# A change to a kernel

A Trainium2 kernel in raw Bass. Each change is traced through the code before it is run; then its result is given, and at the end why.

## The inputs

From the reference program:

~~~python
kernel_name = 'mk_xattn_seq_d2_seqx_r8_e36e69'
~~~

The reference program's inputs, by name, type and shape:

~~~text
x: float32 [64, 128, 128]
ctx_1024: float32 [64, 77, 128]
mask_Bx1xSxS2_fk0: float32 [64, 1, 128, 77]
L0_xattn_Wq: float32 [128, 128]
L0_xattn_bq: float32 [128]
L0_xattn_Wk: float32 [128, 128]
L0_xattn_bk: float32 [128]
L0_xattn_Wv: float32 [128, 128]
L0_xattn_bv: float32 [128]
L0_xattn_Wo: float32 [128, 128]
L0_xattn_bo: float32 [128]
L0_xattn_gamma: float32 [128]
L0_xattn_beta: float32 [128]
L1_xattn_attn_norm_w: float32 [128]
L1_xattn_to_qkv_w: float32 [128, 3072]
L1_xattn_to_out_w: float32 [1024, 128]
L1_xattn_persist_mem: float32 [16, 16, 64]
L1_xattn_mem_pool_norm_w: float32 [128]
L1_xattn_to_mem_tokens_w: float32 [128, 128]
L1_xattn_ff_norm_w: float32 [128]
L1_xattn_ff_w1: float32 [128, 682]
L1_xattn_ff_b1: float32 [682]
L1_xattn_ff_w2: float32 [341, 128]
L1_xattn_ff_b2: float32 [128]
~~~

## The kernel

This version passes the check below. Parts that the changes do not touch are left out, as marked.

~~~python
from contextlib import ExitStack
from functools import partial
import numpy as np
import concourse.bass as bass
from concourse import mybir
ALU = mybir.AluOpType
ACT = mybir.ActivationFunctionType
F32 = mybir.dt.float32
BF16 = mybir.dt.bfloat16
F32R = mybir.dt.float32r
AX_X = mybir.AxisListType.X
B, S, D = 64, 128, 128
S2 = 77
H = 16
HD0 = D // H
GROUP = 4
DH = 64
INNER = H * DH
PAIRS = H // 2
SEG = 64
NSEG = S // SEG
NPM, NM = 16, 16
PRE = 1 + NPM
VROW = HD0 * GROUP + HD0
KEYS = SEG + PRE
VW = DH + 1
DFF = 341
FCH = 3
FROWS = [128, 128, DFF - 256]
LN_EPS, RMS_EPS = 1e-5, 1.1920929e-07
CLAMP = 50.0
BANK = 512
NEG = -1e30
CHUNKS = 4
QK = ("q0", "k0", "q1", "k1")
def banks(ctx, nc, psum, stage, first_bank, n_banks, tasks, same_bank=()):
    names = [t[0] for t in tasks]
    steps_on = [n > 0 and name not in same_bank for n, name in enumerate(names)]
    place = [sum(steps_on[:n + 1]) % n_banks for n in range(len(names))]
    fills = [ctx.enter_context(nc.semaphore(f"{stage}_bank{first_bank + n}_filled")) for n in range(n_banks)]
    def in_bank_of(task):
        n = names.index(task)
        users = [m for m in range(len(names)) if place[m] == place[n]]
        return users, users.index(n)
    def at(task):
        return psum[:, first_bank + place[names.index(task)], :]
    def fill(task):
        return fills[place[names.index(task)]]
    def is_filled(task, seq):
        users, position = in_bank_of(task)
        return fill(task), seq * len(users) + (position + 1)
    def is_free(task, seq):
        users, position = in_bank_of(task)
        _, read, k, per_seq = tasks[users[position - 1]]
        if position > 0:
            return read, seq * per_seq + k
        return read, 0 if first(seq) else seq * per_seq + (k - per_seq)
    return at, fill, is_filled, is_free
def steps(semaphore, *names):
    return semaphore, lambda name, seq: seq * len(names) + (names.index(name) + 1)
def wait(eng, signal_count):
    signal, count = signal_count
    if not (isinstance(count, int) and count <= 0):
        eng.wait_ge(signal, count)
def passed(eng, signal):
    eng.sem_inc(signal, 1)
def first(seq):
    return isinstance(seq, int) and seq == 0
def build(nc, seq_pack, mask_t, ctx_in, cross_pack, cols_pack, rows_pack, to_qkv_w, to_out_w, persist_mem, to_mem_tokens_w, ff_w1, ff_w2,
          c_rope, c_tables, c_select, out):
    with ExitStack() as ctx:
        def sb(name, shape, dt=F32):
            return ctx.enter_context(nc.sbuf_tensor(name, shape, dt))
        def sem(name):
            return ctx.enter_context(nc.semaphore(name))
        psum = ctx.enter_context(nc.psum_tensor("psum", [128, 8, BANK], F32))
        memv_dram = nc.dram_tensor("memv_dram", (B, INNER), F32, kind="Internal").ap()
        cross_w = sb("cross_w", [128, 5 * D + GROUP])
        wq, wk, wv, wo, ident = (cross_w[:, D * n:D * (n + 1)] for n in range(5))
# ... lines 80 to 86 left out
        BQ, BK, BV, NW, PW, FW = range(6)
# ... lines 88 to 96 left out
        shift_b = sb("shift_b", [128, S], BF16)
        seq_in = sb("seq_in", [128, S + S2 + D])
        xT, ctxT, x_sb = seq_in[:, 0:S], seq_in[:, S:S + S2], seq_in[:, S + S2:]
        maskT = sb("maskT", [S2, S])
        wT = sb("wT", [S2, S])
        xb = sb("xb", [S, D])
        q0T = sb("q0T", [D, S])
        k0T = sb("k0T", [D, S2])
        kmask = sb("kmask", [D, GROUP, S2])
        v0 = sb("v0", [S2, GROUP, GROUP * VROW])
        ones0 = sb("ones0", [S2, GROUP * VROW])
        z0 = sb("z0", [S2, H, S])
        rden0 = sb("rden0", [128, S])
        c0T = sb("c0T", [D, S])
        r0 = sb("r0", [S, D])
        t0g = sb("t0g", [S, D])
        y = sb("y", [S, D])
        ysq = sb("ysq", [S, D])
        xn = sb("xn", [S, D])
        st0 = sb("st0", [S, 16])
        bn0 = sb("bn0", [S, 6])
        y_keep = sb("y_keep", [S, D])
# ... lines 119 to 124 left out
        vall = [sb(f"vall{s}", [KEYS, H * VW]) for s in range(NSEG)]
# ... lines 126 to 136 left out
        half_gate = sb("half_gate", [128, FCH, S])
        tanh_gate = sb("tanh_gate", [128, FCH, S])
# ... lines 139 to 142 left out
        HALF = (S2 + 1) // 2
# ... lines 144 to 162 left out
        zeros_step = sem("zeros_step")
        zeros_set = sem("zeros_set")
# ... lines 165 to 170 left out
        inputs_in = sem("inputs_in")
        wT_ready = sem("wT_ready")
        xb_ready = sem("xb_ready")
        k0_ready = sem("k0_ready")
        qkv0_ready = sem("qkv0_ready")
        kmask_ready = sem("kmask_ready")
        z_ready = sem("z_ready")
        clip_ready = sem("clip_ready")
        exp0_ready = sem("exp0_ready")
        c0T_ready = sem("c0T_ready")
        var0_ready, rstd0_ready = sem("var0_ready"), sem("rstd0_ready")
        ms0_ready, rms0_ready = sem("ms0_ready"), sem("rms0_ready")
        ms1_ready, rms1_ready = sem("ms1_ready"), sem("rms1_ready")
        centred_ready = sem("centred_ready")
        r_ready = sem("r_ready")
        xn_ready = sem("xn_ready")
        cross_step = sem("cross_step")
        ykeep_ready = sem("ykeep_ready")
        xnT_lo_ready = sem("xnT_lo_ready")
# ... lines 190 to 208 left out
        x1b_ready = sem("x1b_ready")
        gate_ready = sem("gate_ready")
        sT_ready = sem("sT_ready")
        tanh_step = sem("tanh_step")
        silu_ready = sem("silu_ready")
        out_ready = sem("out_ready")
        out_stored = sem("out_stored")
        cross_at, cross_fill, cross_filled, cross_free = banks(ctx, nc, psum, "cross", 0, 2, [
            ("qkv", qkv0_ready, 1, 1), *[(f"score{t}", z_ready, t + 1, 4) for t in range(4)],
            ("pv", c0T_ready, 1, 1), ("wo", r_ready, 1, 1)])
        self_at, self_fill, self_filled, self_free = banks(ctx, nc, psum, "self", 2, 4, [
            ("xnT", xnT_lo_ready, 1, 1), ("q0", rope_ready, 1, 4), ("k0", rope_ready, 2, 4), ("v0", v_ready, 1, 2),
            ("q1", rope_ready, 3, 4), ("k1", rope_ready, 4, 4),
            *[(f"{name}T", q_ready if name[0] == "q" else k_ready, int(name[1]) + 1, 2) for name in QK],
            ("v1", v_ready, 2, 2),
            *[(f"max{t}", max_ready, t + 1, 4) for t in range(4)],
            *[(f"score{t}", probs_ready, t + 1, 4) for t in range(4)],
            *[(f"pv{t}", o_ready, t + 1, 4) for t in range(4)]])
        ff_at, ff_fill, ff_filled, ff_free = banks(ctx, nc, psum, "ff", 6, 2, [
# ... lines 228 to 230 left out
        cross_steps = steps(cross_step, "rden0", "bn", "mean", "y")
# ... lines 232 to 240 left out
        CROSS_WEIGHTS_IN, WEIGHTS_IN = 16 * len(cross_loads), 16 * len(weight_loads)
        chunk = [slice(HALF * k // CHUNKS, HALF * (k + 1) // CHUNKS) for k in range(CHUNKS)]
        def columns(name):
            lo = INNER * (name[0] == "k") + BANK * int(name[1])
            return slice(lo, lo + BANK)
        block = ctx.enter_context(nc.Block())
        def pipeline(eng, body, rest_of_setup=lambda: None):
            body(0, None, None)
            rest_of_setup()
            body(1, 0, None)
            body(2, 1, 0)
            with eng.Fori(1, B - 2) as i:
                body(i + 2, i + 1, i)
            body(None, B - 1, B - 2)
            body(None, None, B - 1)
        @block.sync
        def _(sp):
            for dst, src in cross_loads:
                sp.dma_start(dst, src).then_inc(cross_w_in, 16)
            def rest_of_setup():
                sp.dma_start(wqkv[:], to_qkv_w).then_inc(wqkv_in, 16)
                for k, tokens in enumerate(chunk):
                    for half in range(2):
                        n = min(tokens.stop, S2 - HALF * half) - tokens.start
                        lo = HALF * half + tokens.start
                        sp.dma_start(ctx_all[B * half:B * (half + 1), tokens.start:tokens.start + n, :],
                                     ctx_in[:, lo:lo + n, :]).then_inc(ctx_all_in[k], 16)
                for dst, src in weight_loads:
                    sp.dma_start(dst, src).then_inc(w_in, 16)
                sp.wait_ge(zeros_set, 3)
                for s in range(NSEG):
                    sp.dma_start(vall[s][SEG + 1:KEYS, 0:H * VW].rearrange("n (h w) -> n h w", h=H)[:, :, 0:DH],
                                 persist_mem.rearrange("h n d -> n h d")).then_inc(pm_v_in, 16)
            def store(f):
                sp.wait_ge(out_ready, f + 1)
                passed(sp, sp_passed)
                sp.dma_start(out[bass.ds(f, 1), :, :].rearrange("b s d -> (b s) d"), out_sb[:]).then_inc(out_stored, 16)
            def body(c, a, f):
                if c is not None:
                    if not first(c):
                        wait(sp, cross_filled("qkv", c - 1))
                        passed(sp, sp_passed)
                    wait(sp, (xb_ready, c))
                    passed(sp, sp_passed)
                    wait(sp, (wT_ready, c))
                    passed(sp, sp_passed)
                    sp.dma_start(seq_in[:], seq_pack[bass.ds(c, 1), :, :].rearrange("b p n -> (b p) n")).then_inc(inputs_in, 16)
                    sp.dma_start(maskT[:], mask_t[bass.ds(c, 1), :, :].rearrange("b k s -> (b k) s")).then_inc(inputs_in, 16)
                if a is not None:
                    if first(a):
                        sp.wait_ge(setup_act, 4)
                        sp.dma_start(memv_dram, memv[:]).then_inc(memv_stored, 16)
                        sp.wait_ge(memv_stored, 16)
                    else:
                        wait(sp, self_filled("pv3", a - 1))
                        passed(sp, sp_passed)
                    for s in range(NSEG):
                        sp.dma_start(vall[s][SEG:SEG + 1, 0:H * VW].rearrange("n (h w) -> n h w", h=H)[:, :, 0:DH],
                                     memv_dram[bass.ds(a, 1), :].rearrange("b (h d) -> b h d", h=H)).then_inc(memv_in, 16)
                if f is not None and not first(f):
                    store(f - 1)
            pipeline(sp, body, rest_of_setup)
            store(B - 1)
            sp.wait_ge(out_stored, 16 * B)
        @block.gpsimd
        def _(pool):
            nc.gpsimd.memset(nhalf[:], -0.5).then_inc(nhalf_set, 1)
            for t in (v0, ones0, *vall, half_gate, tanh_gate):
                nc.gpsimd.memset(t[:], 0.0).then_inc(zeros_step, 1)
            pool.wait_ge(zeros_step, 6)
            nc.gpsimd.memset(ones0[:].rearrange("k (r w) -> k r w", r=GROUP)[:, :, 0:HD0], 1.0).then_inc(zeros_set, 1)
            for s in range(NSEG):
                nc.gpsimd.memset(vall[s][:, 0:H * VW].rearrange("n (h w) -> n h w", h=H)[:, :, DH:VW], 1.0).then_inc(zeros_step, 1)
            pool.wait_ge(zeros_step, 8)
            for s in range(NSEG):
                mem_col = vall[s][SEG:SEG + 1, 0:H * VW].rearrange("n (h w) -> n h w", h=H)[:, :, DH:VW]
                nc.gpsimd.memset(mem_col, float(NM)).then_inc(zeros_set, 1)
            pool.wait_ge(setup_dve, 1)
            def body(c, a, f):
                def rotated(name):
                    pool.wait_ge(rope_ready, a * 4 + (QK.index(name) + 1))
                    sl = columns(name)
                    nc.gpsimd.tensor_tensor(ra[:, sl], ra[:, sl], rb[:, sl], ALU.add).then_inc(rot_ready, 1)
                def clamped(t):
                    lim = CLAMP * float(HD0) ** 0.5
                    zt = z0[:, 4 * t:4 * t + 4, :]
                    pool.wait_ge(z_ready, c * 4 + (t + 1))
                    passed(pool, pool_passed)
                    nc.gpsimd.tensor_scalar(zt, zt, lim, -lim, ALU.min, ALU.max).then_inc(clip_ready, 1)
                if c is not None:
                    pool.wait_ge(k0_ready, c + 1)
                    nc.gpsimd.tensor_tensor(kmask[:], headmask.unsqueeze(2).broadcast_to([D, GROUP, S2]),
                                            k0T[:].unsqueeze(1).broadcast_to([D, GROUP, S2]), ALU.mult).then_inc(kmask_ready, 1)
                if f is not None:
                    pool.wait_ge(ms1_ready, f + 1)
                    nc.gpsimd.tensor_tensor(st1[:, 2:3], st1[:, 0:1], nhalf[:], ALU.pow).then_inc(rms1_ready, 1)
                if a is not None:
                    if first(a):
                        pool.wait_ge(setup_dve, 4)
                        nc.gpsimd.tensor_tensor(pool_st[:, 1:2], pool_st[:, 0:1], nhalf[0:B, :], ALU.pow).then_inc(setup_pool, 1)
                    rotated("q0")
                    rotated("k0")
                if c is not None:
                    clamped(0)
                    clamped(1)
                if a is not None:
                    rotated("q1")
                    rotated("k1")
                if c is not None:
                    clamped(2)
                    clamped(3)
                if a is not None:
                    if first(a):
                        pool.wait_ge(setup_act, 3)
                    else:
                        wait(pool, self_filled("score3", a - 1))
                    mk = memk[:, bass.ds(a, 1), :].rearrange("p b c -> p c b").unsqueeze(2).broadcast_to([128, PAIRS, NSEG, 1])
                    nc.gpsimd.tensor_copy(kall[:, :, :, SEG:SEG + 1], mk).then_inc(memk_ready, 1)
                if f is not None:
                    pool.wait_ge(gate_ready, f + 1)
                    wait(pool, (sT_ready, f))
                    nc.gpsimd.tensor_tensor(ug[:], tanh_gate[:], half_gate[:], ALU.mult).then_inc(tanh_step, 1)
                    pool.wait_ge(tanh_step, f + 1)
                    nc.gpsimd.tensor_tensor(ug[:], ug[:], half_gate[:], ALU.add).then_inc(silu_ready, 1)
                if c is not None:
                    pool.wait_ge(inputs_in, c * 32 + 32)
                    wait(pool, (xn_ready, c))
                    nc.gpsimd.tensor_tensor(xb[:], x_sb[:], bo_rep[:], ALU.add).then_inc(xb_ready, 1)
                    if first(c):
                        pool.wait_ge(wqkv_hi_ready, 1)
                        nc.gpsimd.tensor_tensor(wqkv_lo[:], wqkv[:], wqkv_hi[:].bitcast(F32), ALU.subtract).then_inc(wqkv_lo_ready, 1)
                if a is not None:
                    pool.wait_ge(xn_ready, a + 1)
                    wait(pool, (x1_ready, a))
                    passed(pool, pool_passed)
                    nc.gpsimd.tensor_scalar(y_keep[:], y[:], 1.0, 0.0, ALU.mult, ALU.add).then_inc(ykeep_ready, 1)
                if f is not None:
                    pool.wait_ge(x1_ready, f + 1)
                    wait(pool, (out_ready, f))
                    nc.gpsimd.tensor_tensor(x1b[:], x1[:], b2_rep[:], ALU.add).then_inc(x1b_ready, 1)
                if c is not None:
                    pool.wait_ge(var0_ready, c + 1)
                    nc.gpsimd.tensor_tensor(st0[:, 3:4], st0[:, 2:3], nhalf[:], ALU.pow).then_inc(rstd0_ready, 1)
                    pool.wait_ge(ms0_ready, c + 1)
                    nc.gpsimd.tensor_tensor(st0[:, 6:7], st0[:, 4:5], nhalf[:], ALU.pow).then_inc(rms0_ready, 1)
            pipeline(pool, body)
        @block.scalar
        def _(act):
            copy = lambda out, in_, **k: nc.scalar.activation(out, in_, ACT.Copy, **k)
            bank = lambda n: psum[:, n, :]
            act.wait_ge(nhalf_set, 1)
            nc.scalar.activation(table_in[:], nhalf[0:1, :], ACT.Exp)
            act.wait_ge(cross_w_in, CROSS_WEIGHTS_IN)
            act.wait_ge(setup_dve, 1)
            act.wait_ge(zeros_set, 3)
            def rest_of_setup():
                act.wait_ge(w_in, WEIGHTS_IN)
                for n in range(FCH):
                    nc.scalar.mul(half_bg[0:FROWS[n], n:n + 1], ff_bias[0:FROWS[n], 1, n:n + 1], 0.5)
            def memory_tokens():
                act.wait_ge(setup_pe, 3)
                copy(pool_nT[:], bank(6)[:, 0:B], scale=cols[:, PW:PW + 1]).then_inc(setup_act, 1)
                act.wait_ge(setup_pe, 4)
                copy(memT[:], bank(7)[:, 0:B]).then_inc(setup_act, 1)
                act.wait_ge(setup_pe, 5)
                copy(memk[:].rearrange("p b c -> p c b"), bank(6).rearrange("p (c b) -> p c b", c=PAIRS))
                copy(memv[:, 0:BANK], bank(7)[0:B, :], scale=float(NM)).then_inc(setup_act, 1)
                act.wait_ge(setup_pe, 6)
                copy(memv[:, BANK:2 * BANK], bank(6)[0:B, :], scale=float(NM))
                pk = bank(7)[:, 0:PAIRS * NPM].rearrange("p (c n) -> p c n", c=PAIRS)
                for s in range(NSEG):
                    last = copy(kall[:, :, s, SEG + 1:KEYS], pk)
                last.then_inc(setup_act, 1)
            def body(c, a, f):
                def values(t):
                    wait(act, self_filled(f"v{t}", a))
                    for s in range(NSEG):
                        dst = vall[s][0:SEG, VW * 8 * t:VW * 8 * (t + 1)].rearrange("n (h w) -> n h w", h=8)[:, :, 0:DH]
                        last = copy(dst, self_at(f"v{t}")[SEG * s:SEG * (s + 1), :].rearrange("n (h d) -> n h d", h=8))
                    last.then_inc(v_ready, 1)
                def turned(t):
                    wait(act, self_filled(f"q{t}T", a))
                    copy(qT[:, 4 * t:4 * t + 4, :].rearrange("p c i -> p (c i)"), self_at(f"q{t}T")).then_inc(q_ready, 1)
                def heads(t):
                    wait(act, ff_filled(f"oT{t}", f))
                    copy(oT[:, 4 * t:4 * t + 4, :].rearrange("p c s -> p (c s)"), ff_at(f"oT{t}")).then_inc(oT_ready, 1)
                def exp_cross(t):
                    act.wait_ge(clip_ready, c * 4 + (t + 1))
                    zt = z0[:, 4 * t:4 * t + 4, :]
                    nc.scalar.activation(zt, zt, ACT.Exp, scale=float(HD0) ** -0.5).then_inc(exp0_ready, 1)
                if a is not None:
                    wait(act, self_filled("xnT", a))
                    copy(xnT_hi[:], self_at("xnT")[:, 0:S], scale=cols[:, NW:NW + 1]).then_inc(xnT_hi_ready, 1)
                if f is not None:
                    heads(0)
                    heads(1)
                if c is not None:
                    wait(act, cross_filled("qkv", c))
                    p = cross_at("qkv")
                    wait(act, (kmask_ready, c))
                    nc.scalar.activation(k0T[:], p[:, S:S + S2], ACT.Identity, bias=cols[:, BK:BK + 1]).then_inc(k0_ready, 1)
                    nc.scalar.activation(q0T[:], p[:, 0:S], ACT.Identity, bias=cols[:, BQ:BQ + 1])
                    copy(v0[:].rearrange("k g (r w) -> k g r w", r=GROUP)[:, :, :, 0:HD0],
                         p[0:S2, 256:384].rearrange("k (g r d) -> k g r d", g=GROUP, r=GROUP)).then_inc(qkv0_ready, 1)
                if f is not None:
                    wait(act, ff_filled("hnT", f))
                    copy(hnT[:], ff_at("hnT")[:, 0:S], scale=cols[:, FW:FW + 1]).then_inc(hnT_ready, 1)
                if c is not None:
                    act.wait_ge(inputs_in, c * 32 + 32)
                    wait(act, (z_ready, c * 4))
                    copy(wT[:], maskT[:], scale=0.5, bias=0.5).then_inc(wT_ready, 1)
                if c is not None and first(c):
                    act.wait_ge(wqkv_in, 16)
                    copy(wqkv_hi[:], wqkv[:]).then_inc(wqkv_hi_ready, 1)
                if a is not None:
                    if first(a):
                        memory_tokens()
                    values(0)
                if f is not None:
                    wait(act, ff_filled("gate", f))
                    for n in range(FCH):
                        m = FROWS[n]
                        for dst, function in ((tanh_gate, ACT.Tanh), (half_gate, ACT.Identity)):
                            last = nc.scalar.activation(dst[0:m, n, :], ff_at("gate")[0:m, S * n:S * (n + 1)], function,
                                                        scale=0.5, bias=half_bg[0:m, n:n + 1])
                    last.then_inc(gate_ready, 1)
                if a is not None:
                    turned(0)
                if c is not None:
                    exp_cross(0)
                    for t in range(1, 4):
                        exp_cross(t)
                if a is not None:
                    turned(1)
                    values(1)
                    act.wait_ge(shift_filled, a + 1)
                    copy(shift_b[0:2 * H, :], shift_at[0:2 * H, :]).then_inc(shift_ready, 1)
                    for t in range(4):
                        wait(act, self_filled(f"score{t}", a))
                        nc.scalar.activation(probs[:, 4 * t:4 * t + 4, :].rearrange("k n i -> k (n i)"),
                                             self_at(f"score{t}")[0:KEYS, :], ACT.Exp, scale=float(DH) ** -0.5).then_inc(probs_ready, 1)
            pipeline(act, body, rest_of_setup)
        @block.vector
        def _(dve):
            V = nc.vector
            def then(ins, steps_of, name, seq):
                semaphore, done = steps_of
                ins.then_inc(semaphore, 1)
                wait(dve, (semaphore, done(name, seq)))
            dve.wait_ge(cross_w_in, CROSS_WEIGHTS_IN)
            dve.wait_ge(setup_pe, 1)
            V.tensor_tensor(bo_rep[:], psum[:, 2, 256:256 + D], bo_rep[:], ALU.add).then_inc(setup_dve, 1)
            dve.wait_ge(zeros_set, 3)
            V.memset(ctx_all[B:2 * B, S2 - HALF:HALF, :], 0.0).then_inc(ctx_sums_step, 1)
            dve.wait_ge(ctx_sums_step, 1)
            def sum_tokens(k):
                dve.wait_ge(ctx_all_in[k], 32)
                V.reduce_sum(ctx_sums[:, k, :], ctx_all[:, chunk[k], :].rearrange("p s d -> p d s"), AX_X).then_inc(ctx_sums_step, 1)
            sum_tokens(0)
            sum_tokens(1)
            def rest_of_setup():
                sum_tokens(3)
                dve.wait_ge(ctx_sums_step, CHUNKS + 1)
                V.reduce_sum(ctx_sums[:, CHUNKS, :], ctx_sums[:, 0:CHUNKS, :].rearrange("p s d -> p d s"), AX_X).then_inc(setup_dve, 1)
                dve.wait_ge(w_in, WEIGHTS_IN)
            def context_means():
                dve.wait_ge(setup_pe, 2)
                V.tensor_scalar(pool_n[:, 0, :], psum[0:B, 7, 0:D], 1.0 / S2, None, ALU.mult).then_inc(setup_dve, 1)
                dve.wait_ge(setup_dve, 3)
                V.tensor_tensor_reduce(out=pool_n[:, 1, :], in0=pool_n[:, 0, :], in1=pool_n[:, 0, :], scale=1.0 / D, scalar=RMS_EPS,
                                       op0=ALU.mult, op1=ALU.add, accum_out=pool_st[:, 0:1]).then_inc(setup_dve, 1)
            def normalised_means():
                dve.wait_ge(setup_pool, 1)
                V.tensor_scalar(pool_n[:, 2, :], pool_n[:, 0, :], pool_st[:, 1:2], None, ALU.mult).then_inc(setup_dve, 1)
            def cast_tables():
                V.tensor_copy(ident_b[:], ident[:])
                V.tensor_copy(causal_b[:], stage2[:, 0:SEG])
                V.tensor_copy(shift_b[:], stage2[:, 2 * SEG:2 * SEG + S])
                V.tensor_copy(select_b[:].rearrange("p n k -> p (n k)"), stage[:]).then_inc(consts_cast, 1)
            def body(c, a, f):
                def rotary(name):
                    wait(dve, self_filled(name, a))
                    sl = columns(name)
                    p = self_at(name).rearrange("n (h d) -> n h d", h=8)
                    V.tensor_tensor(ra[:, sl].rearrange("n (h d) -> n h d", h=8), p,
                                    rope[:, 0, :].unsqueeze(1).broadcast_to([S, 8, DH]), ALU.mult)
                    p = self_at(name).rearrange("n (h e t) -> n h e t", h=8, t=2)[:, :, :, ::-1]
                    V.tensor_tensor(rb[:, sl].rearrange("n (h e t) -> n h e t", h=8, t=2), p,
                                    rope[:, 1, :].rearrange("n (e t) -> n e t", t=2).unsqueeze(1).broadcast_to([S, 8, DH // 2, 2]),
                                    ALU.mult).then_inc(rope_ready, 1)
                def masked(t):
                    wait(dve, cross_filled(f"score{t}", c))
                    V.tensor_tensor(z0[:, 4 * t:4 * t + 4, :], cross_at(f"score{t}")[0:S2, :].rearrange("k (h q) -> k h q", h=4),
                                    wT[:].unsqueeze(1).broadcast_to([S2, 4, S]), ALU.mult).then_inc(z_ready, 1)
                def context_sums():
                    wait(dve, cross_filled("pv", c))
                    V.reciprocal(rden0[:], cross_at("pv")[:, S:2 * S]).then_inc(cross_step, 1)
                def context():
                    wait(dve, (cross_step, cross_steps[1]("rden0", c)))
                    V.tensor_tensor(c0T[:], cross_at("pv")[:, 0:S], rden0[:], ALU.mult).then_inc(c0T_ready, 1)
                def normalised(t):
                    wait(dve, self_filled(f"pv{t}", a))
                    p = self_at(f"pv{t}")[:, 0:4 * VW].rearrange("n (h w) -> n h w", h=4)
                    then(V.reciprocal(rden1[:, 4 * t:4 * t + 4].unsqueeze(2), p[:, :, DH:VW]), self_steps, f"rden{t}", a)
                    V.tensor_tensor(o[:].rearrange("i (f n h) d -> i f h n d", f=2, h=2)[:, t // 2, t % 2, :, :], p[:, :, 0:DH],
                                    rden1[:, 4 * t:4 * t + 4].unsqueeze(2).broadcast_to([S, 4, DH]), ALU.mult).then_inc(o_ready, 1)
                if a is not None:
                    dve.wait_ge(xnT_hi_ready, a + 1)
                    V.scalar_tensor_tensor(out=xnT_lo[:], in0=self_at("xnT")[:, 0:S], scalar=cols[:, NW:NW + 1],
                                           in1=xnT_hi[:].bitcast(F32), op0=ALU.mult, op1=ALU.subtract).then_inc(xnT_lo_ready, 1)
                    rotary("q0")
                    if first(a):
# ... lines 553 to 565 left out
                if f is not None:
                    if not first(f):
                        wait(dve, ff_filled("hnT", f - 1))
                    dve.wait_ge(rms1_ready, f + 1)
                    V.tensor_scalar(hn[:], x1[:], st1[:, 2:3], None, ALU.mult).then_inc(hn_ready, 1)
                if a is not None:
                    rotary("q1")
# ... lines 573 to 577 left out
                    for t in range(4):
                        masked(t)
                    if first(c):
                        sum_tokens(2)
                if a is not None:
                    for t in range(2):
                        wait(dve, self_filled(f"k{t}T", a))
                        V.tensor_copy(kall[:, 4 * t:4 * t + 4, :, 0:SEG],
                                      self_at(f"k{t}T").rearrange("p (c s j) -> p c s j", c=4, s=NSEG)).then_inc(k_ready, 1)
                if a is not None:
                    for t in range(4):
                        wait(dve, self_filled(f"max{t}", a))
                        V.reduce_max(mx[:, 4 * t:4 * t + 4], self_at(f"max{t}")[:, 0:4 * KEYS].rearrange("i (n k) -> i n k", n=4),
                                     AX_X).then_inc(max_ready, 1)
                    dve.wait_ge(max_ready, a * 4 + 4)
                    then(V.tensor_scalar(mt[:, 0, :], mx[:], -1.0, None, ALU.mult), self_steps, "hi", a)
                    V.scalar_tensor_tensor(out=mt[:, 1, :], in0=mx[:], scalar=-1.0, in1=mt[:, 0, :],
                                           op0=ALU.mult, op1=ALU.subtract).then_inc(mt_ready, 1)
                if c is not None:
                    context_sums()
                    context()
                if f is not None:
                    wait(dve, ff_filled("lin", f))
                    dve.wait_ge(silu_ready, f + 1)
                    for n in range(FCH):
                        m = FROWS[n]
                        last = V.scalar_tensor_tensor(out=sT[0:m, n, :], in0=ff_at("lin")[0:m, S * n:S * (n + 1)],
                                                      scalar=ff_bias[0:m, 0, n:n + 1], in1=ug[0:m, n, :], op0=ALU.add, op1=ALU.mult)
                    last.then_inc(sT_ready, 1)
                if c is not None:
                    wait(dve, cross_filled("wo", c))
                    dve.wait_ge(xb_ready, c + 1)
                    V.tensor_tensor(r0[:], cross_at("wo")[:, 0:D], xb[:], ALU.add).then_inc(r_ready, 1)
                    dve.wait_ge(r_ready, c + 1)
                    then(V.bn_stats(bn0[:], r0[:]), cross_steps, "bn", c)
                    passed(dve, dve_passed)
                    then(V.bn_aggr(st0[:, 0:2], bn0[:]), cross_steps, "mean", c)
                    V.tensor_scalar(st0[:, 2:3], st0[:, 1:2], LN_EPS, None, ALU.add).then_inc(var0_ready, 1)
                    V.scalar_tensor_tensor(out=t0g[:], in0=r0[:], scalar=st0[:, 0:1], in1=ga_rep[:],
                                           op0=ALU.subtract, op1=ALU.mult).then_inc(centred_ready, 1)
                if c is not None:
                    wait(dve, (ykeep_ready, c))
# ... lines 620 to 632 left out
                if c is not None:
                    if not first(c):
                        wait(dve, self_filled("xnT", c - 1))
                    dve.wait_ge(rms0_ready, c + 1)
                    V.tensor_scalar(xn[:], y[:], st0[:, 6:7], None, ALU.mult).then_inc(xn_ready, 1)
                if a is not None:
                    normalised(1)
# ... lines 640 to 643 left out
        def _(pe):
            mm = partial(nc.tensor.matmul, start=True, stop=True, skip_group_check=True)
            bank = lambda n: psum[:, n, :]
            pe.wait_ge(cross_w_in, CROSS_WEIGHTS_IN)
            mm(bank(2)[:, 256:256 + D], cols[:, BV:BV + 1].broadcast_to([D, S]), wo[:]).then_inc(setup_pe, 1)
            def rest_of_setup():
                pe.wait_ge(w_in, WEIGHTS_IN)
                pe.wait_ge(wqkv_lo_ready, 1)
            def context_means():
                pe.wait_ge(setup_dve, 2)
                mm(bank(7)[0:B, 0:D], stage2[:, SEG:2 * SEG], ctx_sums[:, CHUNKS, :]).then_inc(setup_pe, 1)
            def memory_tokens():
                pe.wait_ge(setup_dve, 5)
                nc.tensor.transpose(bank(6)[:, 0:B], pool_n[:, 2, :], ident[0:B, 0:B]).then_inc(setup_pe, 1)
                pe.wait_ge(setup_act, 1)
                mm(bank(7)[:, 0:B], wmem[:], pool_nT[:]).then_inc(setup_pe, 1)
                pe.wait_ge(setup_act, 2)
                for n in range(PAIRS):
                    mm(bank(6)[:, B * n:B * (n + 1)], wqkv[:, INNER + 128 * n:INNER + 128 * (n + 1)], memT[:])
                mm(bank(7)[0:B, :], memT[:], wqkv[:, 2 * INNER:2 * INNER + BANK]).then_inc(setup_pe, 1)
                pe.wait_ge(setup_act, 3)
                mm(bank(6)[0:B, :], memT[:], wqkv[:, 2 * INNER + BANK:3 * INNER])
                for n in range(PAIRS):
                    last = nc.tensor.transpose(bank(7)[:, NPM * n:NPM * (n + 1)], pm_sb[:, 128 * n:128 * (n + 1)], ident[0:NPM, 0:NPM])
                last.then_inc(setup_pe, 1)
            q_upper = qT[:].bitcast(BF16).rearrange("p c (i t) -> p c i t", t=2)[:, :, :, 1]
            k_upper = kall[:].bitcast(BF16).rearrange("p c s (k t) -> p c s k t", t=2)[:, :, :, :, 1]
            def body(c, a, f):
                def project(name):
                    lo = INNER * "qkv".index(name[0]) + BANK * int(name[1])
                    wait(pe, self_free(name, a))
                    w = slice(lo, lo + BANK)
                    mm(self_at(name), xnT_hi[:], wqkv_hi[:, w], stop=False)
                    mm(self_at(name), xnT_hi[:], wqkv_lo[:, w], start=False, stop=False)
                    mm(self_at(name), xnT_lo[:], wqkv_hi[:, w], start=False).then_inc(self_fill(name), 1)
                def cross_scores(*groups):
                    for g in groups:
                        wait(pe, cross_free(f"score{g}", c))
                    for r in range(GROUP):
                        for g in groups:
                            rows = slice(32 * g, 32 * (g + 1))
                            last = mm(cross_at(f"score{g}")[0:S2, S * r:S * (r + 1)], kmask[rows, r, :], q0T[rows, :], start=r == 0)
                            if r == GROUP - 1:
                                last.then_inc(cross_fill(f"score{g}"), 1)
                def weigh_cross(*groups):
                    for r in range(GROUP):
                        window = slice(32 * r, 32 * (r + 1))
                        for g in groups:
                            mm(cross_at("pv")[32 * g:32 * (g + 1), 0:S], v0[:, g, window], z0[:, 4 * g + r, :], start=r == 0)
                        for g in groups:
                            last = mm(cross_at("pv")[32 * g:32 * (g + 1), S:2 * S], ones0[:, window], z0[:, 4 * g + r, :], start=False)
                    return last
                def turn(name):
                    wait(pe, self_free(f"{name}T", a))
                    pe.wait_ge(rot_ready, a * 4 + (QK.index(name) + 1))
                    lo = columns(name).start
                    for n in range(4):
                        last = nc.tensor.transpose(self_at(f"{name}T")[:, 128 * n:128 * (n + 1)],
                                                   ra[:, lo + 128 * n:lo + 128 * (n + 1)], ident[:])
                    last.then_inc(self_fill(f"{name}T"), 1)
                def maxima(half):
                    if half == 1:
                        wait(pe, self_free("max3", a))
                    for t in (2 * half, 2 * half + 1):
                        p = self_at(f"max{t}")[:, 0:4 * KEYS].rearrange("i (n k) -> i n k", n=4)
                        mm(p[:, :, 0:SEG], ident_b[:], causal_b[:].unsqueeze(1).broadcast_to([128, 4, SEG]), stop=False)
                    for n in range(4):
                        for h in range(2):
                            t, dims = 2 * half + h, slice(DH * h, DH * (h + 1))
                            for s in range(NSEG):
                                queries = slice(SEG * s, SEG * (s + 1))
                                last = mm(self_at(f"max{t}")[queries, KEYS * n:KEYS * (n + 1)], q_upper[dims, 4 * half + n, queries],
                                          k_upper[dims, 4 * half + n, s, :], start=False)
                            if n == 3:
                                last.then_inc(self_fill(f"max{t}"), 1)
                def scores(half):
                    wait(pe, self_free(f"score{2 * half + 1}", a))
                    for n in range(4):
                        for s in range(NSEG):
                            for h in range(2):
                                t, dims = 2 * half + h, slice(DH * h, DH * (h + 1))
                                mm(self_at(f"score{t}")[0:KEYS, S * n + SEG * s:S * n + SEG * (s + 1)], kall[dims, 4 * half + n, s, :],
                                   qT[dims, 4 * half + n, SEG * s:SEG * (s + 1)], start=n == 0 and s == 0, stop=False)
                def less_maxima(t):
                    for n in range(4):
                        last = mm(self_at(f"score{t}")[0:KEYS, S * n:S * (n + 1)], select_b[:, 4 * t + n, :], shift_b[:], start=False)
                    last.then_inc(self_fill(f"score{t}"), 1)
                def weigh(t):
                    for n in range(4):
                        for s in range(NSEG):
                            w = VW * head_of(t, n)
                            last = mm(self_at(f"pv{t}")[SEG * s:SEG * (s + 1), VW * n:VW * (n + 1)],
                                      probs[:, 4 * t + n, SEG * s:SEG * (s + 1)], vall[s][:, w:w + VW])
                    last.then_inc(self_fill(f"pv{t}"), 1)
                def turn_heads(t):
                    wait(pe, ff_free(f"oT{t}", f))
                    pe.wait_ge(o_ready, f * 4 + (2 * t + 2))
                    for n in range(4):
                        pair = 4 * t + n
                        last = nc.tensor.transpose(ff_at(f"oT{t}")[:, 128 * n:128 * (n + 1)],
                                                   o[:, 2 * pair:2 * pair + 2, :].rearrange("n h d -> n (h d)"), ident[:])
                    last.then_inc(ff_fill(f"oT{t}"), 1)
# ... lines 746 to 765 left out
                if f is not None:
                    wait(pe, ff_free("out", f))
                    for n in range(PAIRS):
                        if n % 4 == 0:
                            pe.wait_ge(oT_ready, f * 2 + (n // 4 + 1))
                        last = mm(ff_at("out")[:, 0:D], oT[:, n, :], wout[:, n, :], start=n == 0, stop=n == PAIRS - 1)
                    last.then_inc(ff_fill("out"), 1)
                if a is not None:
                    project("k0")
# ... lines 775 to 779 left out
                if f is not None:
                    wait(pe, ff_free("hnT", f))
                    pe.wait_ge(hn_ready, f + 1)
                    nc.tensor.transpose(ff_at("hnT")[:, 0:S], hn[:], ident[:]).then_inc(ff_fill("hnT"), 1)
                if c is not None:
                    pe.wait_ge(qkv0_ready, c + 1)
                    pe.wait_ge(kmask_ready, c + 1)
                    cross_scores(0, 1)
                if f is not None:
                    pe.wait_ge(hnT_ready, f + 1)
                    for name, part in (("gate", 1), ("lin", 0)):
                        wait(pe, ff_free(name, f))
                        for n in range(FCH):
                            lo = DFF * part + 128 * n
                            last = mm(ff_at(name)[0:FROWS[n], S * n:S * (n + 1)], w1[:, lo:lo + FROWS[n]], hnT[:])
                        last.then_inc(ff_fill(name), 1)
                if a is not None:
                    turn("q0")
                    turn("k0")
                if c is not None:
                    cross_scores(2, 3)
                if a is not None:
                    turn("q1")
                    project("v1")
                    turn("k1")
                if c is not None:
                    wait(pe, cross_free("pv", c))
                    pe.wait_ge(exp0_ready, c * 4 + 2)
                    weigh_cross(0, 1)
                    pe.wait_ge(exp0_ready, c * 4 + 4)
                    weigh_cross(2, 3).then_inc(cross_fill("pv"), 1)
                if a is not None:
                    if first(a):
                        pe.wait_ge(setup_act, 4)
                        pe.wait_ge(consts_cast, 1)
                    pe.wait_ge(q_ready, a * 2 + 2)
                    pe.wait_ge(k_ready, a * 2 + 2)
                    pe.wait_ge(memk_ready, a + 1)
                    maxima(0)
                    maxima(1)
                    scores(0)
                    if f is not None:
                        pe.wait_ge(gate_ready, f + 1)
                    pe.wait_ge(mt_ready, a + 1)
                    mm(shift_at[0:2 * H, :], mt[:].rearrange("i p h -> i (p h)"), ident_b[:]).then_inc(shift_filled, 1)
                    scores(1)
                    pe.wait_ge(shift_ready, a + 1)
                if c is not None:
                    pe.wait_ge(c0T_ready, c + 1)
                    mm(cross_at("wo")[:, 0:D], c0T[:], wo[:]).then_inc(cross_fill("wo"), 1)
                if a is not None:
                    for t in range(4):
                        less_maxima(t)
                if f is not None:
                    wait(pe, ff_free("down", f))
                    pe.wait_ge(sT_ready, f + 1)
                    for n in range(FCH):
                        m = FROWS[n]
                        last = mm(ff_at("down")[:, 0:D], sT[0:m, n, :], w2[0:m, n, :], start=n == 0, stop=n == FCH - 1)
                    last.then_inc(ff_fill("down"), 1)
                if a is not None:
                    if first(a):
                        pe.wait_ge(pm_v_in, 16 * NSEG)
                    pe.wait_ge(v_ready, a * 2 + 2)
                    pe.wait_ge(memv_in, a * 32 + 32)
# ... lines 845 to 853 left out
def constants():
# ... lines 855 to 862 left out
    stack = np.tile(np.eye(SEG), (2, 1)).astype(f)
    causal = np.tile(np.where(i[None, :] > i[:, None], NEG, 0.0), (2, 1)).astype(f)
    shift = np.tile(np.concatenate([np.zeros((64, SEG)), np.where(i[:, None] > i[None, :], NEG, 0.0)]), (1, NSEG)).astype(f)
# ... lines 866 to 891 left out
def kernel(**inputs):
    import concourse.bacc as bacc
    from concourse.bass_utils import run_bass_kernel_spmd
    nc = bacc.Bacc("TRN2", target_bir_lowering=False, num_devices=1)
    arrays, args = {}, []
    for n, value in enumerate(layout(inputs)):
        value = np.ascontiguousarray(value)
        arrays[f"in_{n}"] = value
        args.append(nc.dram_tensor(f"in_{n}", value.shape, mybir.dt.from_np(value.dtype), kind="ExternalInput").ap())
    out = nc.dram_tensor("out", (B, S, D), F32, kind="ExternalOutput").ap()
    build(nc, *args, out)
    return run_bass_kernel_spmd(nc, [arrays], core_ids=[0]).results[0]["out"]
~~~

## The check

Each version is built for the chip and then run in the instruction-level simulator with its race detector on. The run must end, and the outputs must be finite and agree with the reference within bounds. A version can fail by a data race, a semaphore race, a deadlock, NaN or inf, wrong values, a read of memory that it has not written, or a refusal by the build. The simulator fills memory that was never written with NaN and refuses most reads of bytes that still belong to an earlier tile.

## Change 1, to the kernel above

~~~diff
--- before.py
+++ after.py
@@ -21,7 +21,7 @@
 NSEG = S // SEG
 NPM, NM = 16, 16
 PRE = 1 + NPM
-VROW = HD0 * GROUP + HD0
+VROW = HD0 + 1
 KEYS = SEG + PRE
 VW = DH + 1
 DFF = 341
@@ -103,10 +103,10 @@
         q0T = sb("q0T", [D, S])
         k0T = sb("k0T", [D, S2])
         kmask = sb("kmask", [D, GROUP, S2])
-        v0 = sb("v0", [S2, GROUP, GROUP * VROW])
-        ones0 = sb("ones0", [S2, GROUP * VROW])
+        v0 = sb("v0", [S2, H, VROW])
         z0 = sb("z0", [S2, H, S])
-        rden0 = sb("rden0", [128, S])
+        rden0 = sb("rden0", [S, H])
+        c0 = sb("c0", [S, D])
         c0T = sb("c0T", [D, S])
         r0 = sb("r0", [S, D])
         t0g = sb("t0g", [S, D])
@@ -177,6 +177,7 @@
         z_ready = sem("z_ready")
         clip_ready = sem("clip_ready")
         exp0_ready = sem("exp0_ready")
+        c0_ready = sem("c0_ready")
         c0T_ready = sem("c0T_ready")
         var0_ready, rstd0_ready = sem("var0_ready"), sem("rstd0_ready")
         ms0_ready, rms0_ready = sem("ms0_ready"), sem("rms0_ready")
@@ -215,7 +216,7 @@
         out_stored = sem("out_stored")
         cross_at, cross_fill, cross_filled, cross_free = banks(ctx, nc, psum, "cross", 0, 2, [
             ("qkv", qkv0_ready, 1, 1), *[(f"score{t}", z_ready, t + 1, 4) for t in range(4)],
-            ("pv", c0T_ready, 1, 1), ("wo", r_ready, 1, 1)])
+            ("pv", c0_ready, 1, 1), ("c0T", c0T_ready, 1, 1), ("wo", r_ready, 1, 1)])
         self_at, self_fill, self_filled, self_free = banks(ctx, nc, psum, "self", 2, 4, [
             ("xnT", xnT_lo_ready, 1, 1), ("q0", rope_ready, 1, 4), ("k0", rope_ready, 2, 4), ("v0", v_ready, 1, 2),
             ("q1", rope_ready, 3, 4), ("k1", rope_ready, 4, 4),
@@ -305,13 +306,13 @@
         @block.gpsimd
         def _(pool):
             nc.gpsimd.memset(nhalf[:], -0.5).then_inc(nhalf_set, 1)
-            for t in (v0, ones0, *vall, half_gate, tanh_gate):
+            for t in (*vall, half_gate, tanh_gate):
                 nc.gpsimd.memset(t[:], 0.0).then_inc(zeros_step, 1)
-            pool.wait_ge(zeros_step, 6)
-            nc.gpsimd.memset(ones0[:].rearrange("k (r w) -> k r w", r=GROUP)[:, :, 0:HD0], 1.0).then_inc(zeros_set, 1)
+            nc.gpsimd.memset(v0[:], 1.0).then_inc(zeros_set, 1)
+            pool.wait_ge(zeros_step, 4)
             for s in range(NSEG):
                 nc.gpsimd.memset(vall[s][:, 0:H * VW].rearrange("n (h w) -> n h w", h=H)[:, :, DH:VW], 1.0).then_inc(zeros_step, 1)
-            pool.wait_ge(zeros_step, 8)
+            pool.wait_ge(zeros_step, 6)
             for s in range(NSEG):
                 mem_col = vall[s][SEG:SEG + 1, 0:H * VW].rearrange("n (h w) -> n h w", h=H)[:, :, DH:VW]
                 nc.gpsimd.memset(mem_col, float(NM)).then_inc(zeros_set, 1)
@@ -338,17 +339,11 @@
                     if first(a):
                         pool.wait_ge(setup_dve, 4)
                         nc.gpsimd.tensor_tensor(pool_st[:, 1:2], pool_st[:, 0:1], nhalf[0:B, :], ALU.pow).then_inc(setup_pool, 1)
-                    rotated("q0")
-                    rotated("k0")
-                if c is not None:
-                    clamped(0)
-                    clamped(1)
-                if a is not None:
-                    rotated("q1")
-                    rotated("k1")
-                if c is not None:
-                    clamped(2)
-                    clamped(3)
+                    for name in QK:
+                        rotated(name)
+                if c is not None:
+                    for t in range(4):
+                        clamped(t)
                 if a is not None:
                     if first(a):
                         pool.wait_ge(setup_act, 3)
@@ -440,8 +435,7 @@
                     wait(act, (kmask_ready, c))
                     nc.scalar.activation(k0T[:], p[:, S:S + S2], ACT.Identity, bias=cols[:, BK:BK + 1]).then_inc(k0_ready, 1)
                     nc.scalar.activation(q0T[:], p[:, 0:S], ACT.Identity, bias=cols[:, BQ:BQ + 1])
-                    copy(v0[:].rearrange("k g (r w) -> k g r w", r=GROUP)[:, :, :, 0:HD0],
-                         p[0:S2, 256:384].rearrange("k (g r d) -> k g r d", g=GROUP, r=GROUP)).then_inc(qkv0_ready, 1)
+                    copy(v0[:, :, 0:HD0], p[0:S2, 256:384].rearrange("k (h d) -> k h d", h=H)).then_inc(qkv0_ready, 1)
                 if f is not None:
                     wait(act, ff_filled("hnT", f))
                     copy(hnT[:], ff_at("hnT")[:, 0:S], scale=cols[:, FW:FW + 1]).then_inc(hnT_ready, 1)
@@ -473,6 +467,10 @@
                 if a is not None:
                     turned(1)
                     values(1)
+                if c is not None:
+                    wait(act, cross_filled("c0T", c))
+                    copy(c0T[:], cross_at("c0T")[:, 0:S]).then_inc(c0T_ready, 1)
+                if a is not None:
                     act.wait_ge(shift_filled, a + 1)
                     copy(shift_b[0:2 * H, :], shift_at[0:2 * H, :]).then_inc(shift_ready, 1)
                     for t in range(4):
@@ -532,12 +530,14 @@
                     wait(dve, cross_filled(f"score{t}", c))
                     V.tensor_tensor(z0[:, 4 * t:4 * t + 4, :], cross_at(f"score{t}")[0:S2, :].rearrange("k (h q) -> k h q", h=4),
                                     wT[:].unsqueeze(1).broadcast_to([S2, 4, S]), ALU.mult).then_inc(z_ready, 1)
-                def context_sums():
+                def context():
                     wait(dve, cross_filled("pv", c))
-                    V.reciprocal(rden0[:], cross_at("pv")[:, S:2 * S]).then_inc(cross_step, 1)
-                def context():
-                    wait(dve, (cross_step, cross_steps[1]("rden0", c)))
-                    V.tensor_tensor(c0T[:], cross_at("pv")[:, 0:S], rden0[:], ALU.mult).then_inc(c0T_ready, 1)
+                    p = cross_at("pv")[:, 0:H * VROW].rearrange("n (h w) -> n h w", h=H)
+                    then(V.reciprocal(rden0[:].unsqueeze(2), p[:, :, HD0:VROW]), cross_steps, "rden0", c)
+                    if not first(c):
+                        wait(dve, cross_filled("c0T", c - 1))
+                    V.tensor_tensor(c0[:].rearrange("n (h d) -> n h d", h=H), p[:, :, 0:HD0],
+                                    rden0[:].unsqueeze(2).broadcast_to([S, H, HD0]), ALU.mult).then_inc(c0_ready, 1)
                 def normalised(t):
                     wait(dve, self_filled(f"pv{t}", a))
                     p = self_at(f"pv{t}")[:, 0:4 * VW].rearrange("n (h w) -> n h w", h=4)
@@ -584,6 +584,8 @@
                         wait(dve, self_filled(f"k{t}T", a))
                         V.tensor_copy(kall[:, 4 * t:4 * t + 4, :, 0:SEG],
                                       self_at(f"k{t}T").rearrange("p (c s j) -> p c s j", c=4, s=NSEG)).then_inc(k_ready, 1)
+                if c is not None:
+                    context()
                 if a is not None:
                     for t in range(4):
                         wait(dve, self_filled(f"max{t}", a))
@@ -593,9 +595,6 @@
                     then(V.tensor_scalar(mt[:, 0, :], mx[:], -1.0, None, ALU.mult), self_steps, "hi", a)
                     V.scalar_tensor_tensor(out=mt[:, 1, :], in0=mx[:], scalar=-1.0, in1=mt[:, 0, :],
                                            op0=ALU.mult, op1=ALU.subtract).then_inc(mt_ready, 1)
-                if c is not None:
-                    context_sums()
-                    context()
                 if f is not None:
                     wait(dve, ff_filled("lin", f))
                     dve.wait_ge(silu_ready, f + 1)
@@ -685,13 +684,11 @@
                             last = mm(cross_at(f"score{g}")[0:S2, S * r:S * (r + 1)], kmask[rows, r, :], q0T[rows, :], start=r == 0)
                             if r == GROUP - 1:
                                 last.then_inc(cross_fill(f"score{g}"), 1)
-                def weigh_cross(*groups):
+                def weigh_cross(g):
                     for r in range(GROUP):
-                        window = slice(32 * r, 32 * (r + 1))
-                        for g in groups:
-                            mm(cross_at("pv")[32 * g:32 * (g + 1), 0:S], v0[:, g, window], z0[:, 4 * g + r, :], start=r == 0)
-                        for g in groups:
-                            last = mm(cross_at("pv")[32 * g:32 * (g + 1), S:2 * S], ones0[:, window], z0[:, 4 * g + r, :], start=False)
+                        for s in range(NSEG):
+                            h, tokens = GROUP * g + r, slice(SEG * s, SEG * (s + 1))
+                            last = mm(cross_at("pv")[tokens, VROW * h:VROW * (h + 1)], z0[:, h, tokens], v0[:, h, :])
                     return last
                 def turn(name):
                     wait(pe, self_free(f"{name}T", a))
@@ -804,10 +801,10 @@
                     turn("k1")
                 if c is not None:
                     wait(pe, cross_free("pv", c))
-                    pe.wait_ge(exp0_ready, c * 4 + 2)
-                    weigh_cross(0, 1)
-                    pe.wait_ge(exp0_ready, c * 4 + 4)
-                    weigh_cross(2, 3).then_inc(cross_fill("pv"), 1)
+                    for g in range(4):
+                        pe.wait_ge(exp0_ready, c * 4 + (g + 1))
+                        last = weigh_cross(g)
+                    last.then_inc(cross_fill("pv"), 1)
                 if a is not None:
                     if first(a):
                         pe.wait_ge(setup_act, 4)
@@ -817,6 +814,11 @@
                     pe.wait_ge(memk_ready, a + 1)
                     maxima(0)
                     maxima(1)
+                if c is not None:
+                    wait(pe, cross_free("c0T", c))
+                    pe.wait_ge(c0_ready, c + 1)
+                    nc.tensor.transpose(cross_at("c0T")[:, 0:S], c0[:], ident[:]).then_inc(cross_fill("c0T"), 1)
+                if a is not None:
                     scores(0)
                     if f is not None:
                         pe.wait_ge(gate_ready, f + 1)
~~~

### Trace

1. Hunks in order.
- `VROW` goes from 40 to `HD0 + 1` = 9.
- `v0` becomes [77, 16, 9]. `ones0` goes, `rden0` becomes [128, 16], and `c0` [128, 128] is new.
- Semaphore `c0_ready` is new.
- The cross list gains `c0T`, and `pv` is now read under `c0_ready`.
- Pool set-up: fewer zero memsets, `v0` set to 1.0, thresholds 4 and 6.
- Pool body: all four `rotated`, then all four `clamped`.
- ACT: new `v0` copy view, and a new `c0T` copy before the shift copy.
- DVE: `context_sums` and `context` merge into one `context`, moved before the maxima.
- PE: `weigh_cross(g)` with tokens on the output partitions, per-group exp waits, and a new transpose before `scores(0)`.

2. Bank placement. With no `same_bank`, `place` is a running sum mod 2: qkv 0, score0 1, score1 0, score2 1, score3 0, pv 1, c0T 0, wo 1. Bank 0 serves qkv, score1, score3, c0T, and bank 1 serves score0, score2, pv, wo. Each bank gets four fills per sequence. Fills come only from PE, one per task: `cross_fill("pv")` on the last `weigh_cross`, `cross_fill("c0T")` on the transpose, `cross_fill("wo")` on the wo matmul. `is_filled("c0T", c)` is 4c+4 and `is_filled("wo", c)` is 4c+4 on the other semaphore. Order in PE program text: score1, score3, c0T for bank 0; score0, score2, pv, wo for bank 1. The counts agree.

3. Is every bank drained before it is rewritten?
- pv: free when `z_ready` ≥ 4c+3, which is score2 read. It is waited.
- c0T: free when `z_ready` ≥ 4c+4, which is score3 read. It is waited.
- wo moved from bank 0 to bank 1 and has no `cross_free` wait. Its predecessor there is pv, read under `c0_ready` c+1. PE itself executes `pe.wait_ge(c0_ready, c + 1)` before the transpose, earlier on the same queue, and `c0_ready` sits on the last DVE read of pv. The bank is drained.
- qkv of c+1 follows c0T. The qkv lines are left out, but PE has already waited `c0T_ready` ≥ c+1 before wo, so ACT's read is over in any case.
- score0 of c+1 waits on `r_ready` ≥ c+1, the reader of wo. Each engine pair on a bank is thus ordered, as the Trainium skill's PSUM page demands for a bank and quadrant.

4. Set-up counts. `zeros_step` gets vall0, vall1, half_gate, tanh_gate = 4, then two column memsets = 6; the waits are 4 and 6. `zeros_set` gets v0 (1) and two `mem_col` memsets = 3; ACT, SP and DVE wait for 3. Could 3 be reached without v0? No: exactly three increments exist, so 3 means all of them. ACT writes `v0[:, :, 0:HD0]` only after that wait. PE reads the ones column after `qkv0_ready`, which follows ACT's wait, so column 8 is initialised and ordered; no later line overwrites it.

5. The new weighing. For g=0, r=0, s=0: h=0, stationary `z0[:, 0, 0:64]` [77, 64], moving `v0[:, 0, :]` [77, 9], output partitions 0–63, columns 0–8. For s=1 the output starts at partition 64. Last trip: h=15, columns 135–143. All 144 columns on 128 partitions are written, fitting 512. `mm` has start and stop true by default, so does clearing bits hurt? The PSUM page says only bits are cleared and data stays; no pv matmul adds to another, so each 9-column block stands. Output start partitions 0 and 64 are legal column tiles. All operands are F32 in SBUF.

6. Values. `h = GROUP * g + r` pairs with `z0[:, 4t:4t+4]`, whose heads come from group t and row r. The V copy splits columns 256:384 as (h d), with h·8+d = 32g+8r+d, equal to the old (g r d). Column 8 gives the key sum of exp; `rden0` inverts it and c0 is [token, (h d)]. The transpose gives c0T [(h d), token], the old layout for `c0T[:], wo[:]`. The result matches mathematically.

7. DVE operands. Reciprocal: input [128, 16, 1] PSUM, output `rden0[:].unsqueeze(2)`. Multiply: one PSUM input, one SBUF broadcast, within the page's limit of one PSUM tensor input. The read of rden0 after its write needs a semaphore on the same engine (vector page); `then(...)` waits `cross_step` ≥ 4c+1. The earlier y step of c−1 made 4c, and bn and mean follow as 4c+2 and 4c+3. The y lines are left out, but y's slot in `cross_steps` is unchanged.

8. Reuse of buffers.
- c0: written at c, last read by PE's transpose of c−1. `wait(dve, cross_filled("c0T", c - 1))` = 4c covers it; c=0 skips it, c=1 waits for 4.
- c0T: ACT writes at c after `cross_filled("c0T", c)`. The wo matmul of c−1 precedes that transpose on PE, and the tensor page states matmuls complete in program order.
- v0: ACT rewrites it after qkv of c is filled, which PE issues after pv of c−1. The same ordering holds.
- z0: masked of c follows context of c−1 on DVE, which waited for pv filled.
- PE reads each z0 group after `exp0_ready` ≥ 4c+g+1, the increment of that group's exp.

9. Does the new order form a cycle? Middle trip (c, a, f all present).
- Pool `rotated("k1")` needs DVE rotary k1; that line and the k1 projection are left out. PE's first need of a clamp is `exp0_ready`, after `turn("k1")`, so the projection lies before it; every printed DVE step between the rotaries and the kT copies is `masked`, needing only the score matmuls. No clamp is needed for a rotation.
- PE `cross_scores(2, 3)` needs z_ready, not clip. `turn("k0")` needs ACT `values(0)`, `project("v1")` needs ACT `turned(0)`; both precede ACT's exp.
- PE pv needs the four exps, from clamps, from masked. All are earlier than DVE's `context`.
- DVE `context` waits pv, which precedes maxima on PE. The kT copies before it need only `turn("k1")`, also before pv.
- PE maxima needs q_ready (ACT `turned(1)`), v_ready (ACT `values(1)`), k_ready (DVE before context), memk_ready (Pool after clamps). ACT's new wait for c0T stands after `turned(1)` and `values(1)`, so it does not block maxima.
- The transpose needs c0_ready, signalled by DVE before its wait on maxima. ACT then copies c0T and goes on to shift, which PE reaches after `scores(0)` and `mt_ready`. `scores(0)` needs max_ready, from DVE after context. The wo wait on c0T_ready comes after all this.
The circle does not close.

10. Edge trips. Body (0, None, None): context, transpose, copy and wo are all under `if c is not None`; no a step stands between. Body (None, 63, 62): all cross steps are skipped on all engines, and `scores(0)` stays under `if a is not None`. `shift_at` is defined in unseen lines; the wait on `gate_ready` before its matmul points to a feed-forward bank, but its bank is not shown.

11. SBUF shrinks: v0 2560 to 576 bytes per partition, ones0 loses 640, rden0 512 to 64, c0 adds 512. One more semaphore is used. The transpose is F32 to PSUM with `ident`, as the passing turns are formed.

12. Weighing. No deciding fault appears in the printed lines. The riskiest new access is wo's write into bank 1 without its own free wait; it is closed by `pe.wait_ge(c0_ready, c + 1)` ahead of the transpose. The residual risk lies in the unseen qkv and `shift_at` lines. The forecast is that the version passes.

Verdict before the run: it passes the check (chance of passing: 90 in 100).

### Result

The version passed the check. It also gave the right result on a Trainium2 chip.

## Why change 1 passed

A near version failed with a data race:

~~~text
RaceCondition: Single-core race (core 0)
WRITE(c0) without proper synchronization with prior op READ(c0) which is PE instruction #53, but this WRITE is only synchronized with PE instructions through #52.
Prior Instruction I-1251 :  PE Matmult wait:S[z_ready]>=4 out=[dt.float32@psum_set:[[4096, 128], [1, 128]]] in=[dt.float32@cross_w_set+512:[[644, 128], [1, 128]], dt.float32@c0_set:[[128, 128], [1, 128]]] start_tensor_calc=True stop_tensor_calc=True is_transpose=True tile_size=(128, 128) tile_position=(0, 0)  update:S[cross_bank0_filled]++1
[cut]
~~~

From that version to this one:

~~~diff
--- before.py
+++ after.py
@@ -817,4 +817,5 @@
                 if c is not None:
                     wait(pe, cross_free("c0T", c))
+                    pe.wait_ge(c0_ready, c + 1)
                     nc.tensor.transpose(cross_at("c0T")[:, 0:S], c0[:], ident[:]).then_inc(cross_fill("c0T"), 1)
                 if a is not None:
~~~

The new transpose on PE reads `c0`, which DVE fills. Its place on the queue orders nothing against DVE, so it needs a wait for the multiply. `pe.wait_ge(c0_ready, c + 1)` is that wait; the count comes from `.then_inc(c0_ready, 1)` on that multiply.

The near version lacks only this line. Its transpose waits just on `cross_free("c0T", c)`, at c = 0 `z_ready` at 4, the printed `wait:S[z_ready]>=4`. That says score3 was read out of bank 0 and nothing about `c0`. PE could pass straight from the weighing (and, on trips that have an `a` step, the maxima; c = 0 has none) to the transpose. DVE's write waits for `cross_filled("pv", c)`, likely PE #52 (the message does not name it), while the read is #53: hence "only synchronized with PE instructions through #52". The guard `cross_filled("c0T", c - 1)` is skipped at c = 0 and covers only the previous trip's read.

The same wait drains bank 1: wo has no `cross_free` wait, and `c0_ready` marks DVE's last read of pv there. That second effect was not run separately. The rule, a semaphore between engines that share bytes, is in the Trainium skill's overview of the engines; the message reports its breach.

The trace in hindsight. Step 9 has the deciding order, "The transpose needs c0_ready", and step 8 the reverse one, `cross_filled("c0T", c - 1)` = 4c. Steps 3 and 12 rest the bank 1 argument on the same wait line; the near run shows its more direct job, the read of `c0` itself. Recounted: pv free at `z_ready` 4c+3, c0T free at 4c+4, c0T filled at 4c+4. Step 3's qkv, step 9's k1 rotary and projection, and step 10's `shift_at` rested on left-out lines; the pass settles those doubts for the simulator, and the right result on the chip is reported separately.

To carry over. When a change puts a staging buffer and a transpose between two engines, check that the transpose waits on the buffer's own producer as well as on its output bank being free, and check whether a matmul without a bank wait also leans on that semaphore.
